# A change to a kernel

A Trainium2 kernel in raw Bass. Each change is traced through the code before it is run; then its result is given, and at the end why.

## The inputs

From the reference program:

~~~python
kernel_name = 'mk_decoder_preln_d1_seqx_r8_3325a3'
~~~

The reference program's inputs, by name, type and shape:

~~~text
x: float32 [4, 256, 256]
ctx_512: float32 [4, 256, 64]
mask_SxS2_bk1: bool [256, 256]
mask_BxS2_bf0: bool [4, 256]
L0_attn_q_w: float32 [256, 256]
L0_attn_q_b: float32 [256]
L0_attn_k_w: float32 [256, 256]
L0_attn_k_b: float32 [256]
L0_attn_v_w: float32 [256, 256]
L0_attn_v_b: float32 [256]
L0_attn_o_w: float32 [256, 256]
L0_attn_o_b: float32 [256]
L0_xattn_Wq: float32 [64, 64]
L0_xattn_bq: float32 [64]
L0_xattn_Wk: float32 [64, 64]
L0_xattn_bk: float32 [64]
L0_ffn_SU_ug: float32 [256]
L0_ffn_SU_dp: float32 [1024]
L0_ffn_Wscale_ug: float32 [2048]
L0_ffn_Wscale_dp: float32 [256]
L0_ffn_W_up: float32 [1024, 256]
L0_ffn_W_gate: float32 [1024, 256]
L0_ffn_W_down: float32 [256, 1024]
~~~

## The kernel

This version passes the check below. Parts that the changes do not touch are left out, as marked.

~~~python
import concourse.bass as bass
import numpy as np
from concourse import mybir
from contextlib import ExitStack
F32 = mybir.dt.float32
F32R = mybir.dt.float32r
BF16 = mybir.dt.bfloat16
U8 = mybir.dt.uint8
I32 = mybir.dt.int32
ALU = mybir.AluOpType
ACT = mybir.ActivationFunctionType
P = 128
BATCH, SEQ, HID = 4, 256, 256
CTX = 64
CTX1 = CTX + 1
HD = 16
HPB = P // HD
INTER = 1024
TOK = BATCH * SEQ
TILES = TOK // P
ST = SEQ // P
FB = HID // P
JB = INTER // P
WDP = 2
WDB = JB // WDP
STAGES = (JB - 1).bit_length()
CHUNK = 512
LN_EPS = 1e-5
Z_EPS = 1e-6
BANKS = 8
WARM, WARM_MORE = 8, 2
MASKED = 3.0e35
HIGHEST = 1.0e20
SW = P + HPB
X_AT = P + 2 * CTX1
RING = 4
ALONE = 2
PAIR = slice(ALONE, BATCH)
ROW_HI, ROW_LO, ROW_ONE, BIAS_ROWS = 0, 32, 64, 65
V_SUG, V_SUD, V_WSUG, V_COLS = 0, 2, 10, 26
K_COLS, Q_COLS = slice(0, HID), slice(HID, 2 * HID)
U_COLS = (slice(SEQ, 2 * SEQ), slice(2 * SEQ, 4 * SEQ))
UG_ORDER = (0, 2, 1, 3)
PASSES = ((0, 1, 0), (0, 0, 0), (1, 1, 0), (1, 0, 0), (0, 0, 1), (1, 0, 1))
X_PASSES = ((0, 0, 0), (1, 0, 0), (0, 1, 0), (1, 1, 0), (0, 0, 1), (1, 0, 1))
HEAD = (("mx", 0), ("u", 0), ("T1", 0), ("u", 1), ("K", 0), ("V", 0), ("Q", 0), ("T1", 1), ("SC", 0),
        ("ST", 0), ("K", 1), ("NUM", 0), ("V", 1), ("T1", 2), ("AT", 0), ("Q", 1), ("OUT", 0), ("ST", 1),
        ("K", 2), ("NUM", 1), ("V", 2), ("SC", 2), ("T1", 3), ("SC", 3), ("AT", 1), ("Q", 2), ("OUT", 1),
        ("ST", 2), ("SC", 1), ("T3", 0), ("K", 3), ("XH", 0), ("V", 3), ("Q", 3), ("NUM", 2), ("ST", 3),)
SIDE = {(0, 3): (("WD", 0), ("WD", 1), ("T3", 1), ("AT", 2),), (0, 4): (("WD", 2),),
        (0, 5): (("WD", 3), ("XH", 1), ("OUT", 2),), (0, 6): (("NUM", 3),), (0, JB): (("AT", 3),),
        (0, JB + 1): (("OUT", 3),), (1, 1): (("T3", 2),), (1, 6): (("T3", 3),), (1, 7): (("XH", 2),),
        (1, JB + 1): (("XH", 3),)}
def hadamard(n):
    h = np.ones((1, 1), np.float32)
    while h.shape[0] < n:
        h = np.block([[h, h], [h, -h]])
    return h.astype(np.float32)
def banks_of(group, i):
    return [(group, i, t) for t in range(2)] if group in ("NUM", "Y", "GG") else [(group, i, 0)]
def schedule():
    order = [g for name, i in HEAD for g in banks_of(name, i)]
    for b in range(ALONE):
        for j in range(JB):
            order += [("GU", JB * b + j, 0)]
            order += [g for name, i in SIDE.get((b, j), ()) for g in banks_of(name, i)]
        order += banks_of("Y", b)
        order += [g for j in (JB, JB + 1, JB + 2) for name, i in SIDE.get((b, j), ()) for g in banks_of(name, i)]
    for j in range(JB):
        order += banks_of("GG", j)
        order += [g for name, i in SIDE.get((ALONE, j), ()) for g in banks_of(name, i)]
    for b in range(ALONE, BATCH):
        order += banks_of("Y", b)
    return [g for g in order if g not in (("SC", 0, 0), ("SC", 1, 0))]
def decoder_kernel(nc, x_first, x, ctx_t, w_qkv, bias, w_o, w_ug, w_d, vec, row, row_wsd, mask, const, out):
    bank_of, turn_of = {}, {}
    for n, group in enumerate(schedule()):
        bank_of[group], turn_of[group] = n % (BANKS - 1), n // (BANKS - 1)
    for b in range(ST):
        bank_of["SC", b, 0], turn_of["SC", b, 0] = BANKS - 1, b
    stack = ExitStack()
    with stack:
        def sb(name, shape, dt=F32):
            return stack.enter_context(nc.sbuf_tensor(name, shape, dt))
        def sem(name):
            return stack.enter_context(nc.semaphore(name))
# ... lines 87 to 90 left out
        wqkv = watt[:, 0:6 * FB * HID].rearrange("p (l c f o) -> p l c f o", l=2, c=3, f=FB)
        wo = watt[:, 6 * FB * HID:].rearrange("p (l f o) -> p l f o", l=2, f=FB)
        mx = sb("mx", [CTX1, CTX1])
# ... lines 94 to 96 left out
        bias_r = sb("bias_r", [BIAS_ROWS, 2 * HID], F32R)
        ones = sb("ones", [BIAS_ROWS, HID], F32R)
# ... lines 99 to 110 left out
        neg1 = sb("neg1", [P, 1])
# ... lines 112 to 114 left out
        xT = sb("xT", [P, 2, 2, FB, SEQ], F32R)
        eq = sb("eq", [P, FB * SEQ])
        ek = sb("ek", [P, ST * HID])
# ... lines 118 to 120 left out
        kp = sb("kp", [P, 2, ST, HID])
        vx = sb("vx", [P, 2, ST * FB, SW])
# ... lines 123 to 154 left out
        qkv_raw = wd_b[:, 0:FB * 3, :].rearrange("p (c f) o -> p c f o", c=3)
        bias_raw = kvs[0:BIAS_ROWS, :, :].rearrange("p b e -> p (b e)")[:, 0:2 * HID]
        bytes_of = score[:, :, :].rearrange("p b s -> p (b s)").bitcast(U8)
        msum = bytes_of[:, 0:TILES * SEQ].rearrange("p (b i s) -> p b i s", b=BATCH, i=ST)
        mkey = bytes_of[:, TILES * SEQ:(TILES + BATCH) * SEQ].rearrange("p (b s) -> p b s", b=BATCH)
        mss = bytes_of[:, (TILES + BATCH) * SEQ:(TILES + BATCH + ST) * SEQ].rearrange("p (i s) -> p i s", i=ST)
        masks = bytes_of[:, TILES * SEQ:(TILES + BATCH + ST) * SEQ]
        bank = [stack.enter_context(nc.psum_tensor(f"bank{i}", [P, 512], F32)) for i in range(BANKS)]
        full = [sem(f"bank_full{i}") for i in range(BANKS)]
        read = [sem(f"bank_read{i}") for i in range(BANKS)]
        probs = bank[BANKS - 1]
        def B(name, i, t=0):
            return bank[bank_of[name, i, t]]
        def wait_full(eng, name, i, t=0):
            eng.wait_ge(full[bank_of[name, i, t]], turn_of[name, i, t] + 1)
        def read_of(name, i, t=0):
            return read[bank_of[name, i, t]]
        def wait_read(eng, name, i, t=0):
            eng.wait_ge(read[bank_of[name, i, t]], turn_of[name, i, t] + 1)
        loads = "x0 x1 x2 cst wk wv wq ctx bias vec row wsd mask wo wd ug0 ug1 ug2 ug3".split()
        ld = {n: sem("ld_" + n) for n in loads}
        st_out = [sem(f"st_out{t}") for t in range(TILES)]
        names = ("fills junk bias_zero ones "
                 "stats1 aggr1 nmean1 eps1 rstd1 xn1 nmr1 stats2 aggr2 eps2 rstd2 stats3 aggr3 nmean3 eps3 rstd3 nmr3 xn3 "
                 "w_hi w_lo0 w_lo1 w_lo2 bias_hi bias ctx_hi ctx_lo u_first u_hi wo_hi wo_lo msum mbias xb had_ready sc_up "
                 "ug_hi ug_lo fly pre_hi pre_lo wd wd_hi "
                 "xT_hi ek eq z_eps z_inv at_hi "
                 "sx logit prob rsum x2 "
                 "sug_neg mix_in mix_out mix_lo1 mix_lo2 mix_lo3 x3_hi xh_hi sg h_hi h_lo y_low h_hi2 h_lo2").split()
        s = {n: sem("s_" + n) for n in names}
        block = stack.enter_context(nc.Block())
        @block.sync
        def _(sp):
            sp.dma_start(first[:, 0:X_AT + ST * HID], x_first).then_inc(ld["x0"], 16)
            sp.dma_start(ctxT, ctx_t).then_inc(ld["ctx"], 16)
            sp.dma_start(qkv_raw[:, 0], w_qkv[0]).then_inc(ld["wk"], 16)
            sp.dma_start(qkv_raw[:, 1], w_qkv[1]).then_inc(ld["wv"], 16)
            sp.dma_start(xs[:, ST:2 * ST, :], x[0]).then_inc(ld["x1"], 16)
            sp.dma_start(qkv_raw[:, 2], w_qkv[2]).then_inc(ld["wq"], 16)
            sp.dma_start(masks, mask).then_inc(ld["mask"], 16)
            sp.dma_start(cst[:, :], const).then_inc(ld["cst"], 16)
            sp.dma_start(xs[:, 2 * ST:, :].rearrange("p (b i) d -> p b (i d)", b=BATCH - 2), x[1:].rearrange("b p i d -> p b (i d)")).then_inc(ld["x2"], 16)
            sp.dma_start(wd_a[:, :, :], w_d).then_inc(ld["wd"], 16)
            sp.dma_start(rows[:, 0:2, :], row).then_inc(ld["row"], 16)
            sp.dma_start(wo_raw, w_o).then_inc(ld["wo"], 16)
            sp.dma_start(vecs[:, :], vec).then_inc(ld["vec"], 16)
            for n, c in enumerate(UG_ORDER):
                if n == 2:
                    sp.wait_ge(s["ctx_lo"], 2)
                    wait_full(sp, "SC", 0)
                sp.dma_start(stage[n], w_ug[c]).then_inc(ld[f"ug{n}"], 16)
            sp.dma_start(rows[:, 2, :], row_wsd).then_inc(ld["wsd"], 16)
            for t in range(TILES):
                wait_read(sp, "Y", t // ST, t % ST)
                sp.dma_start(out[:, t, :], xs[:, t, :]).then_inc(st_out[t], 16)
            for t in range(TILES):
                sp.wait_ge(st_out[t], 16)
        @block.gpsimd
        def _(pool):
            g = nc.gpsimd
            def rstd_of(n, b):
                two = slice(2 * b, 2 * b + 2)
                pool.wait_ge(s[f"aggr{n}"], 2 * b + 2)
                g.tensor_scalar(veps[:, n - 1, two], mv[:, n - 1, two, 1], LN_EPS, 1.0, ALU.add, ALU.mult).then_inc(s[f"eps{n}"], 1)
                pool.wait_ge(s[f"eps{n}"], b + 1)
                g.tensor_tensor(rstd[:, n - 1, two], veps[:, n - 1, two], mhalf[:, 0:2], ALU.pow).then_inc(s[f"rstd{n}"], 1)
            def shift_of(n, b):
                two = slice(2 * b, 2 * b + 2)
                pool.wait_ge(s[f"rstd{n}"], b + 1)
                pool.wait_ge(s[f"nmean{n}"], b if n == 1 else b + 1)
                g.tensor_tensor(nmr[:, n - 1, two], nmean[:, n - 1, two], rstd[:, n - 1, two], ALU.mult).then_inc(s[f"nmr{n}"], 1)
            def ctx_lo(c):
                cols = U_COLS[c]
                pool.wait_ge(s["ctx_hi"], c + 1)
                g.tensor_tensor(ctxr[:, 1, cols], ctxT[:, cols], ctxr[:, 0, cols].bitcast(F32), ALU.subtract)\
                    .then_inc(s["ctx_lo"], 1)
            def w_lo(c):
                pool.wait_ge(s["w_hi"], c + 1)
                g.tensor_tensor(wqkv[:, 1, c], qkv_raw[:, c], wqkv[:, 0, c].bitcast(F32), ALU.subtract).then_inc(s[f"w_lo{c}"], 1)
            def wo_lo():
                pool.wait_ge(s["wo_hi"], 1)
                g.tensor_tensor(wo[:, 1, :, :], wo_raw, wo[:, 0, :, :].bitcast(F32), ALU.subtract).then_inc(s["wo_lo"], 1)
            def scale_up():
                pool.wait_ge(ld["vec"], 16)
                g.tensor_tensor(sc_up[:, :], vecs[:, V_WSUG:V_WSUG + JB], vecs[:, V_SUD:V_SUD + JB], ALU.mult).then_inc(s["sc_up"], 1)
            def mask_sum():
                pool.wait_ge(ld["mask"], 16)
                both, keys = msum.bitcast(I32), mkey.bitcast(I32)
                for i in range(ST):
                    g.tensor_tensor(both[:, :, i, :], mss[:, i:i + 1, :].bitcast(I32).to_broadcast([P, BATCH, SEQ // 4]),
                                    keys, ALU.add).then_inc(s["msum"], 1)
            def add_ob(b):
                if b == 0:
                    pool.wait_ge(ld["row"], 16)
                pool.wait_ge(s["xn1"], 2 * b + 2)
                two = slice(2 * b, 2 * b + 2)
                g.tensor_tensor(xs[:, two, :], xs[:, two, :], rows[:, 0:1, :].to_broadcast([P, ST, HID]), ALU.add)\
                    .then_inc(s["xb"], 1)
# ... lines 253 to 263 left out
            def ug_lo(n):
                c = UG_ORDER[n]
                pool.wait_ge(s["ug_hi"], n + 1)
                g.tensor_tensor(wug[:, 1, :, c * CHUNK:(c + 1) * CHUNK], stage[n],
                                wug[:, 0, :, c * CHUNK:(c + 1) * CHUNK].bitcast(F32), ALU.subtract).then_inc(s["ug_lo"], 1)
            def x3_lo(b):
                pool.wait_ge(s["x3_hi"], b + 1)
                g.tensor_tensor(x3T[:, b % 2, 1, :, :], mix[:, :, :], x3T[:, b % 2, 0, :, :].bitcast(F32), ALU.subtract)\
                    .then_inc(s[f"mix_lo{b}"], 1)
            def h_lo(n):
                pool.wait_ge(s["h_hi"], n + 1)
                g.tensor_tensor(hs[:, 1, n % JB, :], sg[:, n % RING, :], hs[:, 0, n % JB, :].bitcast(F32), ALU.subtract)\
                    .then_inc(s["h_lo"], 1)
            def h_lo_pair(j):
                for i, b in enumerate(range(ALONE, BATCH)):
                    pool.wait_ge(s["h_hi2"], 2 * j + i + 1)
                    g.tensor_tensor(hs_of[b][:, 1, j, :], sg2[:, j % RING, i, :], hs_of[b][:, 0, j, :].bitcast(F32),
                                    ALU.subtract).then_inc(s["h_lo2"], 1)
# ... lines 282 to 347 left out
        def _(act):
# ... lines 349 to 353 left out
            def table(function, n):
                a.activation(table_in[:, n:n + 1], neg1[:, :], function)
            def one_rows():
                a.mul(ones[:, :], neg1[0:BIAS_ROWS, :].to_broadcast([BIAS_ROWS, HID]), -1.0).then_inc(s["ones"], 1)
            def negate_mean(n, b):
                two = slice(2 * b, 2 * b + 2)
                act.wait_ge(s[f"aggr{n}"], 2 * b + 2)
                a.mul(nmean[:, n - 1, two], mv[:, n - 1, two, 0], -1.0).then_inc(s[f"nmean{n}"], 1)
            def ctx_hi(c):
                cols = U_COLS[c]
                act.wait_ge(ld["ctx"], 16)
                a.copy(ctxr[:, 0, cols], ctxT[:, cols]).then_inc(s["ctx_hi"], 1)
            def mask_bias():
                act.wait_ge(s["msum"], 2)
                a.mul(mbias[:, :, :].rearrange("p t s -> p (t s)"), bytes_of[:, 0:TILES * SEQ], MASKED).then_inc(s["mbias"], 1)
            def mx_copy():
                wait_full(act, "mx", 0)
                a.mul(mx[:, :], B("mx", 0)[0:CTX1, 0:CTX1], -float(CTX) ** -0.5).then_inc(read_of("mx", 0), 1)
            def u_copy():
                wait_full(act, "u", 0)
                a.copy(u_first, B("u", 0)[0:CTX1, 0:SEQ]).then_inc(s["u_first"], 1)
            def u_hi(c):
                wait_full(act, "u", c)
                cols = U_COLS[c]
                a.copy(ux[:, 0, cols], B("u", c)[0:CTX1, cols.start - c * 512:cols.stop - c * 512]).then_inc(s["u_hi"], 1)
            def wo_hi():
                act.wait_ge(ld["wo"], 16)
                a.copy(wo[:, 0, :, :], wo_raw).then_inc(s["wo_hi"], 1)
            def w_hi(name, c):
                act.wait_ge(ld[name], 16)
                a.copy(wqkv[:, 0, c], qkv_raw[:, c]).then_inc(s["w_hi"], 1)
            def bias_hi(cols):
                act.wait_ge(ld["bias"], 16)
                a.copy(bias_r[:, cols], bias_raw[:, cols]).then_inc(s["bias_hi"], 1)
            def normalise(n, b, into):
                act.wait_ge(s[f"nmr{n}"], b if n == 1 else b + 1)
                if b >= 2:
                    wait_full(act, "T1" if n == 1 else "T3", b - 2)
                if n == 3 and b == 0:
                    act.wait_ge(s["ug_lo"], 1)
                for i in range(ST):
                    t = ST * b + i
                    a.activation(into[:, b % 2, i, :], xs[:, t, :], ACT.Identity, bias=nmr[:, n - 1, t:t + 1],
                                 scale=rstd[:, n - 1, t:t + 1]).then_inc(s[f"xn{n}"], 1)
            def xT_hi(b):
                wait_full(act, "T1", b)
                if b >= 2:
                    wait_full(act, "Q", b - 2)
                a.copy(xT[:, b % 2, 0, :, :].rearrange("p f s -> p (f s)"), B("T1", b)[:, :]).then_inc(s["xT_hi"], 1)
            def score_evac(b):
                wait_full(act, "SC", b)
                a.copy(score[:, b - ST, :], B("SC", b)[:, :]).then_inc(read_of("SC", b), 1)
            def exp_k(b):
                wait_full(act, "K", b)
                if b:
                    wait_read(act, "K", b - 1)
                a.activation(ek[:, :], B("K", b)[:, :], ACT.Exp, bias=neg1[:, :]).then_inc(s["ek"], 1)
            def exp_q(b):
                wait_full(act, "Q", b)
                if b:
                    wait_read(act, "Q", b - 1)
                else:
                    wait_full(act, "SC", 0)
                a.activation(eq[:, :], B("Q", b)[:, :], ACT.Exp, bias=neg1[:, :]).then_inc(s["eq"], 1)
            def at_hi(b):
                wait_full(act, "AT", b)
                if b:
                    wait_full(act, "OUT", b - 1)
                a.copy(aT[:, 0, :, :].rearrange("p g s -> p (g s)"), B("AT", b)[:, :]).then_inc(s["at_hi"], 1)
            def hadamards():
                act.wait_ge(ld["cst"], 16)
                act.wait_ge(ld["vec"], 16)
                for k in range(FB):
                    a.activation(had_x[:, k, :], had, ACT.Copy, scale=vecs[:, V_SUG + k:V_SUG + k + 1]).then_inc(s["had_ready"], 1)
                act.wait_ge(s["had_ready"], 2)
                a.mul(had_x[:, 2, :], had_x[:, 1, :].bitcast(F32), -1.0)
                a.copy(had_d[:, :], had).then_inc(s["had_ready"], 1)
            def ug_hi(n):
                c = UG_ORDER[n]
                act.wait_ge(ld[f"ug{n}"], 16)
                a.copy(wug[:, 0, :, c * CHUNK:(c + 1) * CHUNK], stage[n]).then_inc(s["ug_hi"], 1)
            def prob(b):
                act.wait_ge(s["logit"], 2 * b + 2)
                for t in range(ST * b, ST * b + ST):
                    i = t % ST
                    a.activation(probs[:, i * SEQ:(i + 1) * SEQ], probs[:, i * SEQ:(i + 1) * SEQ], ACT.Exp, bias=low[:, t:t + 1], scale=-1.0,
                                 accum_out=row_sum[:, t:t + 1]).then_inc(s["prob"], 1)
            def negate_sug():
                act.wait_ge(ld["vec"], 16)
                a.mul(sug_neg[:, :], vecs[:, V_SUG + 1:V_SUG + 2], -1.0).then_inc(s["sug_neg"], 1)
            def mix_in(b):
                wait_full(act, "T3", b)
                if b >= 2:
                    act.wait_ge(s[f"mix_lo{b - 1}"], 1)
                else:
                    wait_read(act, "K", BATCH - 1)
                a.activation(mix[:, 0, :], B("T3", b)[:, 0:SEQ], ACT.Copy, scale=vecs[:, V_SUG:V_SUG + 1]).then_inc(s["mix_in"], 1)
            def x3_hi(b):
                if b == 0:
                    wait_full(act, "T3", b)
                else:
                    wait_read(act, "T3", b)
                if b >= 2:
                    wait_full(act, "XH", b - 2)
                src = mix[:, :, :].rearrange("p f s -> p (f s)") if b else B("T3", b)[:, :]
                a.copy(x3T[:, b % 2, 0, :, :].rearrange("p f s -> p (f s)"), src).then_inc(s["x3_hi"], 1)
            def xh_hi(b):
                wait_full(act, "XH", b)
                if b >= 2:
                    wait_full(act, "WD", WDB - 1)
                a.mul(xh[b][:, 0, :, :].rearrange("p f s -> p (f s)"), B("XH", b)[:, :], float(HID) ** -0.5)\
                    .then_inc(s["xh_hi"], 1)
            def pre_hi(n):
                part = slice(n * JB // 2, (n + 1) * JB // 2)
                act.wait_ge(s["fly"], 2 * STAGES)
                if n:
                    wait_full(act, "Q", BATCH - 1)
                a.copy(pre[n][:, 0, :, :], wd_b[:, part, :]).then_inc(s["pre_hi"], 1)
            def wd_hi(n):
                act.wait_ge(s["wd"], n + 1)
                a.mul(wdh[:, 0, WDP * n:WDP * (n + 1), :].rearrange("p j o -> p (j o)"), B("WD", n)[:, :],
                      float(INTER) ** -0.5).then_inc(s["wd_hi"], 1)
# ... lines 476 to 484 left out
            def h_hi(n):
                wait_read(act, "GU", n)
                if n == 0:
                    wait_full(act, "SC", 1)
                if n % JB == 0 and n:
                    wait_full(act, "Y", n // JB - 1, 1)
                a.copy(hs[:, 0, n % JB, :], sg[:, n % RING, :]).then_inc(s["h_hi"], 1)
            def silu_pair(j):
                wait_full(act, "GG", j, 0)
                if j >= RING:
                    act.wait_ge(s["h_lo2"], 2 * (j - RING) + 2)
                a.activation(sg2[:, j % RING, :, :].rearrange("p b s -> p (b s)"), B("GG", j, 0)[:, :], ACT.Silu,
                             scale=vecs[:, V_WSUG + JB + j:V_WSUG + JB + j + 1]).then_inc(read_of("GG", j, 0), 1)
            def h_hi_pair(j):
                wait_read(act, "GG", j, 1)
                if j == 0:
                    wait_full(act, "Y", ALONE - 1, 1)
                for i, b in enumerate(range(ALONE, BATCH)):
                    a.copy(hs_of[b][:, 0, j, :], sg2[:, j % RING, i, :]).then_inc(s["h_hi2"], 1)
            mx_copy()
            one_rows()
            w_hi('wk', 0)
            bias_hi(K_COLS)
            xT_hi(0)
            w_hi('wv', 1)
            bias_hi(Q_COLS)
            u_hi(0)
            w_hi('wq', 2)
            u_hi(1)
            exp_k(0)
            u_copy()
            negate_mean(1, 1)
# ... lines 517 to 627 left out
        def _(dve):
            v = nc.vector
            def ln_stats(n, b):
                two = slice(2 * b, 2 * b + 2)
                for t in range(2 * b, 2 * b + 2):
                    if n == 3:
                        dve.wait_ge(s["x2"], t + 1)
                    if n == 1:
                        dve.wait_ge(ld[f"x{min(b, 2)}"], 16)
                    v.bn_stats(st[:, n - 1, t, :], xs[:, t, :]).then_inc(s[f"stats{n}"], 1)
                for t in range(2 * b, 2 * b + 2):
                    dve.wait_ge(s[f"stats{n}"], t + 1)
                    v.bn_aggr(mv[:, n - 1, t, :], st[:, n - 1, t, :]).then_inc(s[f"aggr{n}"], 1)
            def normalise1(b):
                dve.wait_ge(s["rstd1"], b + 1)
                for t in range(ST * b, ST * b + ST):
                    v.tensor_scalar(xn[:, b % 2, t % ST, :], xs[:, t, :], mv[:, 0, t, 0:1], rstd[:, 0, t:t + 1],
                                    ALU.subtract, ALU.mult).then_inc(s["xn1"], 1)
            def bias_lo(n, cols):
                low_row = slice(ROW_LO, ROW_LO + 1)
                dve.wait_ge(s["bias_hi"], n + 1)
                v.tensor_tensor(bias_r[low_row, cols], bias_raw[low_row, cols], bias_r[low_row, cols].bitcast(F32), ALU.subtract)\
                    .then_inc(s["bias"], 1)
            def u_lo(c):
                dve.wait_ge(s["u_hi"], c + 1)
                cols = U_COLS[c]
                if c == 0:
                    dve.wait_ge(s["u_first"], 1)
                v.tensor_tensor(ux[:, 1, cols], B("u", c)[0:CTX1, cols.start - c * 512:cols.stop - c * 512],
                                ux[:, 0, cols].bitcast(F32), ALU.subtract).then_inc(read_of("u", c), 1)
            def wo_lo():
                dve.wait_ge(s["wo_hi"], 1)
                v.tensor_tensor(wo[:, 1, :, :], wo_raw, wo[:, 0, :, :].bitcast(F32), ALU.subtract).then_inc(s["wo_lo"], 1)
            def at_lo(b):
                dve.wait_ge(s["at_hi"], b + 1)
                v.tensor_tensor(aT[:, 1, :, :].rearrange("p g s -> p (g s)"), B("AT", b)[:, :],
                                aT[:, 0, :, :].rearrange("p g s -> p (g s)").bitcast(F32), ALU.subtract)\
                    .then_inc(read_of("AT", b), 1)
            def w_lo(c):
                dve.wait_ge(s["w_hi"], c + 1)
                v.tensor_tensor(wqkv[:, 1, c], qkv_raw[:, c], wqkv[:, 0, c].bitcast(F32), ALU.subtract).then_inc(s[f"w_lo{c}"], 1)
            def xT_lo(b):
                dve.wait_ge(s["xT_hi"], b + 1)
                v.tensor_tensor(xT[:, b % 2, 1, :, :].rearrange("p f s -> p (f s)"), B("T1", b)[:, :],
                                xT[:, b % 2, 0, :, :].rearrange("p f s -> p (f s)").bitcast(F32), ALU.subtract)\
                    .then_inc(read_of("T1", b), 1)
            def elu_k(b):
                dve.wait_ge(s["ek"], b + 1)
                if b >= 2:
                    wait_full(dve, "ST", b - 2)
                v.scalar_tensor_tensor(kp[:, b % 2, :, :].rearrange("p i d -> p (i d)"), ek[:, :], 1.0, B("K", b)[:, :],
                                       ALU.min, ALU.max).then_inc(read_of("K", b), 1)
            def v_add(b):
                wait_full(dve, "V", b)
                if b == 0:
                    dve.wait_ge(s["fills"], 2)
                    dve.wait_ge(ld["row"], 16)
                if b >= 2:
                    wait_full(dve, "ST", b - 2)
                v.tensor_tensor(vx[:, b % 2, :, 0:P].rearrange("p (i g) e -> p i g e", i=ST),
                                B("V", b)[:, :].rearrange("p (i g e) -> p i g e", i=ST, g=FB),
                                rows[:, 1:2, :].rearrange("p i (g e) -> p i g e", g=FB).to_broadcast([P, ST, FB, P]),
                                ALU.add).then_inc(read_of("V", b), 1)
            def elu_q(b):
                dve.wait_ge(s["eq"], b + 1)
                if b >= 2:
                    wait_full(dve, "NUM", b - 2, ST - 1)
                v.scalar_tensor_tensor(qT[:, b % 2, :, :], eq[:, :].rearrange("p (m s) -> p m s", m=FB), 1.0,
                                       B("Q", b)[:, :].rearrange("p (m s) -> p m s", m=FB),
                                       ALU.min, ALU.max).then_inc(read_of("Q", b), 1)
            def diagonal(b):
                wait_full(dve, "ST", b)
                v.tensor_tensor(kvs[:, b, :], B("ST", b)[:, 0:FB * SW], diag_mask, ALU.mult).then_inc(read_of("ST", b), 1)
            def num_of(b, i):
                return B("NUM", b, i)[:, 0:FB * SW].rearrange("p (g e) -> p g e", g=FB)
            def attend(b):
                for i in range(ST):
                    wait_full(dve, "NUM", b, i)
                    v.tensor_scalar(ze[:, b % 2, i, :].rearrange("p (g h) -> p g h", g=FB), num_of(b, i)[:, :, P:SW], Z_EPS, None,
                                    ALU.add).then_inc(s["z_eps"], 1)
                dve.wait_ge(s["z_eps"], 2 * b + 2)
                v.reciprocal(zi[:, b % 2, :, :], ze[:, b % 2, :, :]).then_inc(s["z_inv"], 1)
                dve.wait_ge(s["z_inv"], b + 1)
                if b >= 2:
                    wait_full(dve, "AT", b - 2)
                for i in range(ST):
                    v.tensor_tensor(at[:, b % 2, i, :].rearrange("p (g h d) -> p g h d", g=FB, d=HD),
                                    num_of(b, i)[:, :, 0:P].rearrange("p g (h d) -> p g h d", d=HD),
                                    zi[:, b % 2, i, :].rearrange("p (g h) -> p g h", g=FB).unsqueeze(3)
                                    .to_broadcast([P, FB, HPB, HD]), ALU.mult).then_inc(read_of("NUM", b, i), 1)
            def add_attn(b):
                wait_full(dve, "OUT", b)
                dve.wait_ge(s["xb"], b + 1)
                two = slice(2 * b, 2 * b + 2)
                v.tensor_tensor(xs[:, two, :], B("OUT", b)[:, :].rearrange("p (t d) -> p t d", t=ST), xs[:, two, :],
                                ALU.add).then_inc(read_of("OUT", b), 1)
                wait_read(dve, "OUT", b)
# ... lines 725 to 746 left out
            def softmax(b):
                two = slice(2 * b, 2 * b + 2)
                dve.wait_ge(s["prob"], 2 * b + 2)
                v.reciprocal(rsum[:, two], row_sum[:, two]).then_inc(s["rsum"], 1)
                dve.wait_ge(s["rsum"], b + 1)
                for t in range(2 * b, 2 * b + 2):
                    v.scalar_tensor_tensor(xs[:, t, :], probs[:, t % ST * SEQ:(t % ST + 1) * SEQ], rsum[:, t:t + 1], xs[:, t, :],
                                           ALU.mult, ALU.add).then_inc(s["x2"], 1)
# ... lines 755 to 758 left out
                v.scalar_tensor_tensor(mix[:, 1, :], B("T3", b)[:, SEQ:2 * SEQ], sug_neg[:, 0:1], mix[:, 0, :], ALU.mult, ALU.add)\
                    .then_inc(s["mix_out"], 1)
                v.scalar_tensor_tensor(mix[:, 0, :], B("T3", b)[:, SEQ:2 * SEQ], vecs[:, V_SUG + 1:V_SUG + 2], mix[:, 0, :],
                                       ALU.mult, ALU.add).then_inc(read_of("T3", b), 1)
# ... lines 763 to 768 left out
                v.tensor_tensor(x3T[:, b % 2, 1, :, :].rearrange("p f s -> p (f s)"), B("T3", b)[:, :],
                                x3T[:, b % 2, 0, :, :].rearrange("p f s -> p (f s)").bitcast(F32), ALU.subtract)\
                    .then_inc(read_of("T3", b), 1)
            def xh_lo(b):
                dve.wait_ge(s["xh_hi"], b + 1)
                v.scalar_tensor_tensor(xh[b][:, 1, :, :].rearrange("p f s -> p (f s)"), B("XH", b)[:, :], float(HID) ** -0.5,
                                       xh[b][:, 0, :, :].rearrange("p f s -> p (f s)").bitcast(F32), ALU.mult, ALU.subtract)\
                    .then_inc(read_of("XH", b), 1)
            def ctx_lo(c):
                cols = U_COLS[c]
                dve.wait_ge(s["ctx_hi"], c + 1)
                v.tensor_tensor(ctxr[:, 1, cols], ctxT[:, cols], ctxr[:, 0, cols].bitcast(F32), ALU.subtract)\
                    .then_inc(s["ctx_lo"], 1)
            def add_ob(b):
                if b == 0:
                    dve.wait_ge(ld["row"], 16)
                dve.wait_ge(s["xn1"], 2 * b + 2)
                two = slice(2 * b, 2 * b + 2)
                v.tensor_tensor(xs[:, two, :], xs[:, two, :], rows[:, 0:1, :].to_broadcast([P, ST, HID]), ALU.add)\
                    .then_inc(s["xb"], 1)
            def scale_up():
                dve.wait_ge(ld["vec"], 16)
                v.tensor_tensor(sc_up[:, :], vecs[:, V_WSUG:V_WSUG + JB], vecs[:, V_SUD:V_SUD + JB], ALU.mult).then_inc(s["sc_up"], 1)
            def pre_lo(n):
                part = slice(n * JB // 2, (n + 1) * JB // 2)
                dve.wait_ge(s["pre_hi"], n + 1)
                v.tensor_tensor(pre[n][:, 1, :, :], wd_b[:, part, :], pre[n][:, 0, :, :].bitcast(F32), ALU.subtract)\
                    .then_inc(s["pre_lo"], 1)
            def wd_scale(n):
                wait_full(dve, "WD", n)
                if n == 0:
                    dve.wait_ge(ld["wsd"], 16)
                w = B("WD", n)[:, :].rearrange("p (j o) -> p j o", o=HID)
                v.tensor_tensor(w, w, rows[:, 2:3, :].to_broadcast([P, WDP, HID]), ALU.mult).then_inc(s["wd"], 1)
            def wd_lo(n):
                dve.wait_ge(s["wd_hi"], n + 1)
                two = slice(WDP * n, WDP * (n + 1))
                v.scalar_tensor_tensor(wdh[:, 1, two, :].rearrange("p j o -> p (j o)"), B("WD", n)[:, :], float(INTER) ** -0.5,
                                       wdh[:, 0, two, :].rearrange("p j o -> p (j o)").bitcast(F32), ALU.mult, ALU.subtract)\
                    .then_inc(read_of("WD", n), 1)
            def hidden(n):
                dve.wait_ge(s["sg"], n + 1)
                if n == 0:
                    dve.wait_ge(s["sc_up"], 1)
                j = n % JB
                v.scalar_tensor_tensor(sg[:, n % RING, :], B("GU", n)[:, SEQ:2 * SEQ], sc_up[:, j:j + 1], sg[:, n % RING, :],
                                       ALU.mult, ALU.mult).then_inc(read_of("GU", n), 1)
            def hidden_pair(j):
                wait_full(dve, "GG", j, 1)
                wait_read(dve, "GG", j, 0)
                both = sg2[:, j % RING, :, :].rearrange("p b s -> p (b s)")
                v.scalar_tensor_tensor(both, B("GG", j, 1)[:, :], sc_up[:, j:j + 1], both, ALU.mult, ALU.mult)\
                    .then_inc(read_of("GG", j, 1), 1)
            def add_y(b):
                for i in range(ST):
                    t = ST * b + i
                    wait_full(dve, "Y", b, i)
                    if t < TILES - 1:
                        v.tensor_tensor(xs[:, t, :], B("Y", b, i)[:, HID:2 * HID], xs[:, t, :], ALU.add).then_inc(s["y_low"], 1)
                        dve.wait_ge(s["y_low"], t + 1)
                    v.tensor_tensor(xs[:, t, :], B("Y", b, i)[:, 0:HID], xs[:, t, :], ALU.add).then_inc(read_of("Y", b, i), 1)
            v.memset(bias_raw, 0.0).then_inc(s['bias_zero'], 1)
            ln_stats(1, 0)
            normalise1(0)
            w_lo(0)
            bias_lo(0, K_COLS)
            xT_lo(0)
            w_lo(1)
            ln_stats(1, 1)
            bias_lo(1, Q_COLS)
            w_lo(2)
            ln_stats(1, 2)
            u_lo(0)
            u_lo(1)
# ... lines 843 to 860 left out
            diagonal(1)
            times_score(0)
            logits(0)
            attend(1)
            elu_k(2)
            softmax(0)
            ln_stats(3, 0)
            at_lo(1)
            v_add(2)
            xT_lo(3)
            add_attn(1)
            ln_stats(2, 1)
            times_score(1)
            x3_lo(0)
            logits(1)
# ... lines 876 to 944 left out
            add_y(2)
            add_y(3)
        @block.tensor
        def _(pe):
            mm = nc.tensor.matmul
            def take(name, i, t=0):
                if turn_of[name, i, t]:
                    pe.wait_ge(read_of(name, i, t), turn_of[name, i, t])
                return B(name, i, t)
            def done(ins, name, i, t=0):
                ins.then_inc(full[bank_of[name, i, t]], 1)
            def warm(n):
                for _ in range(n):
                    mm(bank[BANKS - 1][:, :], junk[:, 0:P], junk, start=True, stop=True)
            def weights_product(_):
                dst = take("mx", 0)
                pe.wait_ge(ld["x0"], 16)
                done(mm(dst[0:CTX1, 0:CTX1], wx[:, CTX1:2 * CTX1], wx[:, 0:CTX1], start=True, stop=True), "mx", 0)
                warm(WARM_MORE)
            def project(c):
                if c == 0:
                    wait_read(pe, "mx", 0)
                    pe.wait_ge(ld["ctx"], 16)
                dst = take("u", c)
                done(mm(dst[0:CTX1, :], mx[:, :], ctxT[:, c * 512:(c + 1) * 512], start=True, stop=True), "u", c)
            def scores(b):
                if b == 0:
                    pe.wait_ge(s["u_first"], 1)
# ... lines 973 to 986 left out
            def turn(name, b, src):
                dst = take(name, b)
                for i in range(ST):
                    if name != "AT":
                        pe.wait_ge(s["xn" + name[1]], ST * b + i + 1)
                    for f in range(FB):
                        ins = nc.tensor.transpose(dst[:, f * SEQ + i * P:f * SEQ + (i + 1) * P], src[:, b % 2, i, f * P:(f + 1) * P],
                                                  ident)
                done(ins, name, b)
            def turn1(b):
                turn("T1", b, xn)
            def turn3(b):
                turn("T3", b, xn3)
            def kv_proj(name, b, c):
                dst = take(name, b)
                pe.wait_ge(s["xT_hi"], b + 1)
                if b == 0:
                    pe.wait_ge(s["w_hi"], c + 1)
                for i in range(ST):
                    into = dst[:, i * HID:(i + 1) * HID]
                    for n, (k, wa, xb) in enumerate(X_PASSES):
                        if b == 0 and i == 0 and wa:
                            pe.wait_ge(s[f"w_lo{c}"], 1)
                        if i == 0 and xb:
                            wait_read(pe, "T1", b)
                        ins = mm(into, xT[:, b % 2, xb, k, i * P:(i + 1) * P], wqkv[:, wa, c, k, :], start=(n == 0),
                                 stop=(name == "V" and n == len(X_PASSES) - 1))
                    if name == "K":
                        if b == 0 and i == 0:
                            pe.wait_ge(s["bias"], 1)
                            pe.wait_ge(s["ones"], 1)
                        ins = mm(into, ones[:, 0:P], bias_r[:, K_COLS], start=False, stop=True)
                done(ins, name, b)
            def k_proj(b):
                kv_proj("K", b, 0)
            def v_proj(b):
                kv_proj("V", b, 1)
            def q_proj(b):
                dst = take("Q", b)
                if b == 0:
                    pe.wait_ge(s["w_lo2"], 1)
                    pe.wait_ge(s["bias"], 2)
                wait_read(pe, "T1", b)
                for m in range(FB):
                    into = dst[:, m * SEQ:(m + 1) * SEQ]
                    for n, (k, wa, xb) in enumerate(PASSES):
                        mm(into, wqkv[:, wa, 2, k, m * P:(m + 1) * P], xT[:, b % 2, xb, k, :], start=(n == 0), stop=False)
                    ins = mm(into, bias_r[:, HID + m * P:HID + (m + 1) * P], ones[:, :], start=False, stop=True)
                done(ins, "Q", b)
            def state(b):
                wait_read(pe, "K", b)
                wait_read(pe, "V", b)
                dst = take("ST", b)
                for g in range(FB):
                    for i in range(ST):
                        ins = mm(dst[:, g * SW:(g + 1) * SW], kp[:, b % 2, i, g * P:(g + 1) * P], vx[:, b % 2, i * FB + g, :],
                                 start=(i == 0), stop=(i == ST - 1))
                done(ins, "ST", b)
# ... lines 1045 to 1053 left out
            def turn_at(b):
                for i in range(ST):
                    wait_read(pe, "NUM", b, i)
                turn("AT", b, at)
            def o_proj(b):
# ... lines 1059 to 1069 left out
            def w_down(n):
                pe.wait_ge(s["pre_lo"], n // 2 + 1)
                dst = take("WD", n)
                for part in range(2):
                    ins = mm(dst[:, :], had_d[:, :], pre[n // 2][:, part, WDP * (n % 2):WDP * (n % 2 + 1), :].rearrange("p n o -> p (n o)"),
                             start=(part == 0), stop=(part == 1))
                done(ins, "WD", n)
# ... lines 1077 to 1120 left out
            def high_products(dst, b, i, j):
                mm(dst[:, :].rearrange("p (l o) -> p l o", l=2), hs_of[b][:, 0, j, i * P:(i + 1) * P], wdh[:, :, j, :],
                   start=(j == 0), stop=(j == JB - 1))
            def low_product(dst, b, i, j):
                return mm(dst[:, 0:HID], hs_of[b][:, 1, j, i * P:(i + 1) * P], wdh[:, 0, j, :], start=False, stop=(j == JB - 1),
                          skip_group_check=True)
            def block_products(dst, b, i, j):
                for n, (wa, hb) in enumerate(((1, 0), (0, 0), (0, 1))):
                    ins = mm(dst[:, 0:HID], hs_of[b][:, hb, j, i * P:(i + 1) * P], wdh[:, wa, j, :],
                             start=(j == 0 and n == 0), stop=(j == JB - 1 and n == 2))
                return ins
# ... lines 1132 to 1182 left out
                for j in range(JB):
                    ins = low_product(dst[0], b, 0, j)
                done(ins, "Y", b, 0)
                for j in range(JB):
                    ins = block_products(dst[1], b, 1, j)
                done(ins, "Y", b, 1)
            steps = {"mx": weights_product, "u": project, "T1": turn1, "SC": scores, "K": k_proj, "V": v_proj, "Q": q_proj,
                     "ST": state, "NUM": numerator, "AT": turn_at, "OUT": o_proj, "T3": turn3, "XH": hadamard_x, "WD": w_down}
            pe.wait_ge(s["junk"], 1)
            warm(WARM)
            for name, i in HEAD:
                steps[name](i)
            for b in range(ALONE):
# ... lines 1196 to 1205 left out
def kernel(**inputs):
# ... lines 1207 to 1209 left out
    def blocks(w):
        return w.reshape(-1, P, w.shape[-1]).transpose(1, 0, 2)
    def columns(w):
        return w.reshape(-1, P).T
# ... lines 1214 to 1217 left out
    arrays = {
# ... lines 1219 to 1227 left out
        "row": np.tile(np.stack([a["L0_attn_o_b"], a["L0_attn_v_b"]]), (P, 1, 1)),
        "row_wsd": np.tile(a["L0_ffn_Wscale_dp"], (P, 1)),
        "mask": np.concatenate([np.tile(a["mask_BxS2_bf0"].reshape(1, -1), (P, 1)), blocks(a["mask_SxS2_bk1"]).reshape(P, -1)], 1),
# ... lines 1231 to 1234 left out
    for name, arr in arrays.items():
        arr = np.ascontiguousarray(arr)
        sent[f"in_{name}"] = arr
        args.append(nc.dram_tensor(f"in_{name}", arr.shape, mybir.dt.from_np(arr.dtype), kind="ExternalInput").ap())
    args.append(nc.dram_tensor("out_0", (P, TILES, HID), F32, kind="ExternalOutput").ap())
# ... lines 1240 to 1243 left out
~~~

## The check

Each version is built for the chip and then run in the instruction-level simulator with its race detector on. The run must end, and the outputs must be finite and agree with the reference within bounds. A version can fail by a data race, a semaphore race, a deadlock, NaN or inf, wrong values, a read of memory that it has not written, or a refusal by the build. The simulator fills memory that was never written with NaN and refuses most reads of bytes that still belong to an earlier tile.

## Change 1, to the kernel above

~~~diff
--- before.py
+++ after.py
@@ -43,10 +43,10 @@
 UG_ORDER = (0, 2, 1, 3)
 PASSES = ((0, 1, 0), (0, 0, 0), (1, 1, 0), (1, 0, 0), (0, 0, 1), (1, 0, 1))
 X_PASSES = ((0, 0, 0), (1, 0, 0), (0, 1, 0), (1, 1, 0), (0, 0, 1), (1, 0, 1))
-HEAD = (("mx", 0), ("u", 0), ("T1", 0), ("u", 1), ("K", 0), ("V", 0), ("Q", 0), ("T1", 1), ("SC", 0),
-        ("ST", 0), ("K", 1), ("NUM", 0), ("V", 1), ("T1", 2), ("AT", 0), ("Q", 1), ("OUT", 0), ("ST", 1),
-        ("K", 2), ("NUM", 1), ("V", 2), ("SC", 2), ("T1", 3), ("SC", 3), ("AT", 1), ("Q", 2), ("OUT", 1),
-        ("ST", 2), ("SC", 1), ("T3", 0), ("K", 3), ("XH", 0), ("V", 3), ("Q", 3), ("NUM", 2), ("ST", 3),)
+HEAD = (("mx", 0), ("u", 0), ("T1", 0), ("u", 1), ("KV", 0), ("Q", 0), ("T1", 1), ("SC", 0),
+        ("ST", 0), ("KV", 1), ("NUM", 0), ("T1", 2), ("AT", 0), ("Q", 1), ("OUT", 0), ("ST", 1),
+        ("KV", 2), ("NUM", 1), ("SC", 2), ("T1", 3), ("SC", 3), ("AT", 1), ("Q", 2), ("OUT", 1),
+        ("ST", 2), ("SC", 1), ("T3", 0), ("XH", 0), ("KV", 3), ("Q", 3), ("NUM", 2), ("ST", 3),)
 SIDE = {(0, 3): (("WD", 0), ("WD", 1), ("T3", 1), ("AT", 2),), (0, 4): (("WD", 2),),
         (0, 5): (("WD", 3), ("XH", 1), ("OUT", 2),), (0, 6): (("NUM", 3),), (0, JB): (("AT", 3),),
         (0, JB + 1): (("OUT", 3),), (1, 1): (("T3", 2),), (1, 6): (("T3", 3),), (1, 7): (("XH", 2),),
@@ -57,7 +57,7 @@
         h = np.block([[h, h], [h, -h]])
     return h.astype(np.float32)
 def banks_of(group, i):
-    return [(group, i, t) for t in range(2)] if group in ("NUM", "Y", "GG") else [(group, i, 0)]
+    return [(group, i, t) for t in range(2)] if group in ("NUM", "Y", "GG", "KV") else [(group, i, 0)]
 def schedule():
     order = [g for name, i in HEAD for g in banks_of(name, i)]
     for b in range(ALONE):
@@ -73,11 +73,16 @@
         order += banks_of("Y", b)
     return [g for g in order if g not in (("SC", 0, 0), ("SC", 1, 0))]
 def decoder_kernel(nc, x_first, x, ctx_t, w_qkv, bias, w_o, w_ug, w_d, vec, row, row_wsd, mask, const, out):
-    bank_of, turn_of = {}, {}
+    bank_of, turn_of, reads_before, before = {}, {}, {}, {}
+    last, reads = {}, [0] * BANKS
     for n, group in enumerate(schedule()):
-        bank_of[group], turn_of[group] = n % (BANKS - 1), n // (BANKS - 1)
+        b = n % (BANKS - 1)
+        bank_of[group], turn_of[group] = b, n // (BANKS - 1)
+        before[group], last[b] = last.get(b), group
+        reads_before[group] = reads[b]
+        reads[b] += group[0] != "KV"
     for b in range(ST):
-        bank_of["SC", b, 0], turn_of["SC", b, 0] = BANKS - 1, b
+        bank_of["SC", b, 0], turn_of["SC", b, 0], reads_before["SC", b, 0] = BANKS - 1, b, b
     stack = ExitStack()
     with stack:
         def sb(name, shape, dt=F32):
@@ -159,18 +164,26 @@
         mkey = bytes_of[:, TILES * SEQ:(TILES + BATCH) * SEQ].rearrange("p (b s) -> p b s", b=BATCH)
         mss = bytes_of[:, (TILES + BATCH) * SEQ:(TILES + BATCH + ST) * SEQ].rearrange("p (i s) -> p i s", i=ST)
         masks = bytes_of[:, TILES * SEQ:(TILES + BATCH + ST) * SEQ]
-        bank = [stack.enter_context(nc.psum_tensor(f"bank{i}", [P, 512], F32)) for i in range(BANKS)]
+        psum = stack.enter_context(nc.psum_tensor("bank", [P, BANKS, 512], F32))
+        bank = [psum[:, i, :] for i in range(BANKS)]
         full = [sem(f"bank_full{i}") for i in range(BANKS)]
         read = [sem(f"bank_read{i}") for i in range(BANKS)]
         probs = bank[BANKS - 1]
         def B(name, i, t=0):
             return bank[bank_of[name, i, t]]
+        def both(i, c):
+            first_bank = bank_of["KV", i, 0]
+            assert bank_of["KV", i, 1] == first_bank + 1
+            return psum[:, first_bank:first_bank + 2, c * HID:(c + 1) * HID]
         def wait_full(eng, name, i, t=0):
             eng.wait_ge(full[bank_of[name, i, t]], turn_of[name, i, t] + 1)
         def read_of(name, i, t=0):
             return read[bank_of[name, i, t]]
         def wait_read(eng, name, i, t=0):
-            eng.wait_ge(read[bank_of[name, i, t]], turn_of[name, i, t] + 1)
+            if name == "KV":
+                eng.wait_ge(s["vx"], i + 1)
+            else:
+                eng.wait_ge(read[bank_of[name, i, t]], reads_before[name, i, t] + 1)
         loads = "x0 x1 x2 cst wk wv wq ctx bias vec row wsd mask wo wd ug0 ug1 ug2 ug3".split()
         ld = {n: sem("ld_" + n) for n in loads}
         st_out = [sem(f"st_out{t}") for t in range(TILES)]
@@ -178,7 +191,7 @@
                  "stats1 aggr1 nmean1 eps1 rstd1 xn1 nmr1 stats2 aggr2 eps2 rstd2 stats3 aggr3 nmean3 eps3 rstd3 nmr3 xn3 "
                  "w_hi w_lo0 w_lo1 w_lo2 bias_hi bias ctx_hi ctx_lo u_first u_hi wo_hi wo_lo msum mbias xb had_ready sc_up "
                  "ug_hi ug_lo fly pre_hi pre_lo wd wd_hi "
-                 "xT_hi ek eq z_eps z_inv at_hi "
+                 "xT_hi ek kp vx eq z_eps z_inv at_hi "
                  "sx logit prob rsum x2 "
                  "sug_neg mix_in mix_out mix_lo1 mix_lo2 mix_lo3 x3_hi xh_hi sg h_hi h_lo y_low h_hi2 h_lo2").split()
         s = {n: sem("s_" + n) for n in names}
@@ -186,8 +199,8 @@
         @block.sync
         def _(sp):
             sp.dma_start(first[:, 0:X_AT + ST * HID], x_first).then_inc(ld["x0"], 16)
+            sp.dma_start(qkv_raw[:, 0], w_qkv[0]).then_inc(ld["wk"], 16)
             sp.dma_start(ctxT, ctx_t).then_inc(ld["ctx"], 16)
-            sp.dma_start(qkv_raw[:, 0], w_qkv[0]).then_inc(ld["wk"], 16)
             sp.dma_start(qkv_raw[:, 1], w_qkv[1]).then_inc(ld["wv"], 16)
             sp.dma_start(xs[:, ST:2 * ST, :], x[0]).then_inc(ld["x1"], 16)
             sp.dma_start(qkv_raw[:, 2], w_qkv[2]).then_inc(ld["wq"], 16)
@@ -404,10 +417,11 @@
                 wait_full(act, "SC", b)
                 a.copy(score[:, b - ST, :], B("SC", b)[:, :]).then_inc(read_of("SC", b), 1)
             def exp_k(b):
-                wait_full(act, "K", b)
+                for i in range(ST):
+                    wait_full(act, "KV", b, i)
                 if b:
-                    wait_read(act, "K", b - 1)
-                a.activation(ek[:, :], B("K", b)[:, :], ACT.Exp, bias=neg1[:, :]).then_inc(s["ek"], 1)
+                    act.wait_ge(s["kp"], b)
+                a.activation(ek[:, :].rearrange("p (i d) -> p i d", i=ST), both(b, 0), ACT.Exp, bias=neg1[:, :]).then_inc(s["ek"], 1)
             def exp_q(b):
                 wait_full(act, "Q", b)
                 if b:
@@ -446,7 +460,7 @@
                 if b >= 2:
                     act.wait_ge(s[f"mix_lo{b - 1}"], 1)
                 else:
-                    wait_read(act, "K", BATCH - 1)
+                    act.wait_ge(s["kp"], BATCH)
                 a.activation(mix[:, 0, :], B("T3", b)[:, 0:SEQ], ACT.Copy, scale=vecs[:, V_SUG:V_SUG + 1]).then_inc(s["mix_in"], 1)
             def x3_hi(b):
                 if b == 0:
@@ -501,13 +515,13 @@
                     wait_full(act, "Y", ALONE - 1, 1)
                 for i, b in enumerate(range(ALONE, BATCH)):
                     a.copy(hs_of[b][:, 0, j, :], sg2[:, j % RING, i, :]).then_inc(s["h_hi2"], 1)
+            w_hi('wk', 0)
             mx_copy()
             one_rows()
-            w_hi('wk', 0)
             bias_hi(K_COLS)
+            bias_hi(Q_COLS)
+            w_hi('wv', 1)
             xT_hi(0)
-            w_hi('wv', 1)
-            bias_hi(Q_COLS)
             u_hi(0)
             w_hi('wq', 2)
             u_hi(1)
@@ -675,19 +689,20 @@
                 dve.wait_ge(s["ek"], b + 1)
                 if b >= 2:
                     wait_full(dve, "ST", b - 2)
-                v.scalar_tensor_tensor(kp[:, b % 2, :, :].rearrange("p i d -> p (i d)"), ek[:, :], 1.0, B("K", b)[:, :],
-                                       ALU.min, ALU.max).then_inc(read_of("K", b), 1)
+                v.scalar_tensor_tensor(kp[:, b % 2, :, :], ek[:, :].rearrange("p (i d) -> p i d", i=ST), 1.0, both(b, 0),
+                                       ALU.min, ALU.max).then_inc(s["kp"], 1)
             def v_add(b):
-                wait_full(dve, "V", b)
+                for i in range(ST):
+                    wait_full(dve, "KV", b, i)
                 if b == 0:
                     dve.wait_ge(s["fills"], 2)
                     dve.wait_ge(ld["row"], 16)
                 if b >= 2:
                     wait_full(dve, "ST", b - 2)
                 v.tensor_tensor(vx[:, b % 2, :, 0:P].rearrange("p (i g) e -> p i g e", i=ST),
-                                B("V", b)[:, :].rearrange("p (i g e) -> p i g e", i=ST, g=FB),
+                                both(b, 1).rearrange("p i (g e) -> p i g e", g=FB),
                                 rows[:, 1:2, :].rearrange("p i (g e) -> p i g e", g=FB).to_broadcast([P, ST, FB, P]),
-                                ALU.add).then_inc(read_of("V", b), 1)
+                                ALU.add).then_inc(s["vx"], 1)
             def elu_q(b):
                 dve.wait_ge(s["eq"], b + 1)
                 if b >= 2:
@@ -832,8 +847,8 @@
             normalise1(0)
             w_lo(0)
             bias_lo(0, K_COLS)
+            w_lo(1)
             xT_lo(0)
-            w_lo(1)
             ln_stats(1, 1)
             bias_lo(1, Q_COLS)
             w_lo(2)
@@ -948,8 +963,8 @@
         def _(pe):
             mm = nc.tensor.matmul
             def take(name, i, t=0):
-                if turn_of[name, i, t]:
-                    pe.wait_ge(read_of(name, i, t), turn_of[name, i, t])
+                if before[name, i, t]:
+                    wait_read(pe, *before[name, i, t])
                 return B(name, i, t)
             def done(ins, name, i, t=0):
                 ins.then_inc(full[bank_of[name, i, t]], 1)
@@ -997,30 +1012,24 @@
                 turn("T1", b, xn)
             def turn3(b):
                 turn("T3", b, xn3)
-            def kv_proj(name, b, c):
-                dst = take(name, b)
+            def kv_proj(b):
                 pe.wait_ge(s["xT_hi"], b + 1)
                 if b == 0:
-                    pe.wait_ge(s["w_hi"], c + 1)
-                for i in range(ST):
-                    into = dst[:, i * HID:(i + 1) * HID]
+                    pe.wait_ge(s["w_hi"], 2)
+                for i in range(ST):
+                    dst = take("KV", b, i)
                     for n, (k, wa, xb) in enumerate(X_PASSES):
                         if b == 0 and i == 0 and wa:
-                            pe.wait_ge(s[f"w_lo{c}"], 1)
+                            pe.wait_ge(s["w_lo0"], 1)
+                            pe.wait_ge(s["w_lo1"], 1)
                         if i == 0 and xb:
                             wait_read(pe, "T1", b)
-                        ins = mm(into, xT[:, b % 2, xb, k, i * P:(i + 1) * P], wqkv[:, wa, c, k, :], start=(n == 0),
-                                 stop=(name == "V" and n == len(X_PASSES) - 1))
-                    if name == "K":
-                        if b == 0 and i == 0:
-                            pe.wait_ge(s["bias"], 1)
-                            pe.wait_ge(s["ones"], 1)
-                        ins = mm(into, ones[:, 0:P], bias_r[:, K_COLS], start=False, stop=True)
-                done(ins, name, b)
-            def k_proj(b):
-                kv_proj("K", b, 0)
-            def v_proj(b):
-                kv_proj("V", b, 1)
+                        mm(dst.rearrange("p (c o) -> p c o", c=2), xT[:, b % 2, xb, k, i * P:(i + 1) * P],
+                           wqkv[:, wa, 0:2, k, :], start=(n == 0), stop=(n == len(X_PASSES) - 1))
+                    if b == 0 and i == 0:
+                        pe.wait_ge(s["bias"], 1)
+                        pe.wait_ge(s["ones"], 1)
+                    done(mm(dst[:, 0:HID], ones[:, 0:P], bias_r[:, K_COLS], start=False, stop=True, skip_group_check=True), "KV", b, i)
             def q_proj(b):
                 dst = take("Q", b)
                 if b == 0:
@@ -1034,8 +1043,8 @@
                     ins = mm(into, bias_r[:, HID + m * P:HID + (m + 1) * P], ones[:, :], start=False, stop=True)
                 done(ins, "Q", b)
             def state(b):
-                wait_read(pe, "K", b)
-                wait_read(pe, "V", b)
+                pe.wait_ge(s["kp"], b + 1)
+                wait_read(pe, "KV", b)
                 dst = take("ST", b)
                 for g in range(FB):
                     for i in range(ST):
@@ -1186,7 +1195,7 @@
                 for j in range(JB):
                     ins = block_products(dst[1], b, 1, j)
                 done(ins, "Y", b, 1)
-            steps = {"mx": weights_product, "u": project, "T1": turn1, "SC": scores, "K": k_proj, "V": v_proj, "Q": q_proj,
+            steps = {"mx": weights_product, "u": project, "T1": turn1, "SC": scores, "KV": kv_proj, "Q": q_proj,
                      "ST": state, "NUM": numerator, "AT": turn_at, "OUT": o_proj, "T3": turn3, "XH": hadamard_x, "WD": w_down}
             pe.wait_ge(s["junk"], 1)
             warm(WARM)
~~~

### Trace

1. Hunks in the diff's order.
 - `HEAD`: `K` and `V` merge into `KV`. `V` 1 and `V` 2 move forward, and `XH` 0 now precedes `KV` 3.
 - `banks_of`: `KV` takes two banks.
 - Bank tables: adds `before` and `reads_before`. The `SC` 0/1 entries get `reads_before` but no `before`.
 - PSUM: one `[P, 8, 512]` tensor. `both(i, c)` views two adjacent banks. `wait_read` of `KV` waits on `s["vx"]`.
 - Semaphores `kp` and `vx` are new.
 - Sync: the `wk` load goes before `ctx`.
 - ACT: `exp_k` reads both banks and waits on `kp`; `mix_in` waits on `kp`; the early calls are reordered.
 - DVE: `elu_k` and `v_add` read `both` and increment `kp` and `vx`; `w_lo(1)` goes before `xT_lo(0)`.
 - PE: `take` waits for the previous group of the bank; `kv_proj` is fused to N=512; `state` waits on `kp` and `vx`.

2. Bank numbers, n mod 7, from the new `HEAD` without `SC` 0 and 1: mx 0→0, u0 1→1, T1_0 2→2, u1 3→3, KV0 4,5→4,5, Q0 6→6, T1_1 7→0, ST0 8→1, KV1 9,10→2,3, NUM0 11,12→4,5, T1_2 13→6, AT0 14→0, Q1 15→1, OUT0 16→2, ST1 17→3, KV2 18,19→4,5, NUM1 20,21→6,0, SC2 22→1, T1_3 23→2, SC3 24→3, AT1 25→4, Q2 26→5, OUT1 27→6, ST2 28→0, T3_0 29→1, XH0 30→2, KV3 31,32→3,4, Q3 33→5, NUM2 34,35→6,0, ST3 36→1. The pairs are (4,5), (2,3), (4,5), (3,4), so the assert in `both` holds each time. The head still has 37 entries, so later banks do not shift.

3. Read counts. Bank 4 carries KV0, NUM0,0, KV2,0, AT1, KV3,1. `reads[b] += group[0] != "KV"` gives `reads_before` 1 for AT1, so its read wait asks for 2. The increments are `read_of("NUM", 0, 0)` and `read_of("AT", 1)`, which makes 2. `full` still counts every group: AT1 has turn 25 // 7 = 3 and waits for 4, met by KV0,0, NUM0,0, KV2,0, AT1. The counting is consistent.

4. Does the fused matmul compute the same values? The moving operand `wqkv[:, wa, 0:2, k, :]` is [128, 2, 256], 512 columns. The output is one whole bank, K in columns 0:256 and V in 256:512. The Trainium skill's page on PSUM limits a matmul output to one bank of 512 fp32 and says `first_mm` clears the bank's bits. Only n=0 has `start`, so the five later passes accumulate, and the bias product with `start=False` adds to columns 0:256. `skip_group_check=True` is on that product, as in `low_product`. The values hold.

5. Operands of `exp_k`, `elu_k`, `v_add`. `both(b, 0)` is [128, 2, 256] with a step of 512 along the same partition. Each instruction has one PSUM tensor input; the others are SBUF. `kp[:, b % 2, :, :]` is [128, 2, 256], and `both(b, 1)` splits to [128, 2, 2, 128], matching `vx` and the broadcast. The name `both` is rebound only locally in `mask_sum` and `hidden_pair`. Shapes close.

6. Does `vx` alone show that the K half was read? `elu_k` increments `kp`, and `v_add` follows it on DVE where printed, for b=2. The skill describes VectorE as strict FIFO with the next operation held behind the pipeline drain; that is not a data-visibility fence, but the concern here is a finished PSUM read, and `state` separately waits `s["kp"], b + 1`. ACT's read is covered through `ek`. The calls for b=0, 1, 3 lie in left-out lines, so their order is not established.

7. Start of the run. `kv_proj(0)` waits for `xT_hi` 1, `w_hi` 2, `w_lo0`, `w_lo1`, the read of T1_0, `bias` 1 and `ones` 1. ACT issues `w_hi('wk')`, `mx_copy`, `one_rows`, both `bias_hi`, `w_hi('wv')`, `xT_hi(0)`. `mx_copy` needs only x0 and warm-up work on PE. DVE issues `w_lo(0)`, `bias_lo(0)`, `w_lo(1)`, `xT_lo(0)`. PE does mx, u0, T1_0, u1 without needing any of these except `mx_copy`. No cycle appears. KV1,1 in bank 3 follows u1, released by `u_lo(1)`, which is printed before the DVE gap.

8. `take` for `SC`: `before["SC", 0, 0]` does not exist, because `schedule()` filters it out. Would `scores` ask for it? The body of `scores` is left out, so nothing is concluded.

9. Each group now waits for its bank's previous group, so the middle trips need checking against DVE order. KV2,0 and KV2,1 follow NUM0, released by `attend(0)`. NUM1,0 follows T1_2 in bank 6. NUM1,1 follows AT0. SC2 follows Q1, T1_3 follows OUT0, SC3 follows ST1, released by `diagonal(1)`, printed early. None of these previous groups has its release placed, in the printed lines, behind its own consumer.

10. AT1, bank 4. PE runs `turn("AT", 1, at)`, whose first line is `dst = take(name, b)`. `before["AT", 1, 0]` is `("KV", 2, 0)`, so PE executes `eng.wait_ge(s["vx"], i + 1)` with i=2: vx ≥ 3. The third `vx` increment comes from `v_add(2)`.

 DVE order as printed and untouched by the diff: `attend(1)`, `elu_k(2)`, `softmax(0)`, `ln_stats(3, 0)`, `at_lo(1)`, `v_add(2)`. `at_lo(1)` starts with `dve.wait_ge(s["at_hi"], b + 1)`, that is at_hi ≥ 2. The second `at_hi` increment comes from ACT's `at_hi(1)`, which first does `wait_full(act, "AT", b)` for AT1: full[4] ≥ 4. The fourth increment there is `done(ins, "AT", 1)`, after the transposes that PE has not started.

 The chain is PE `take("AT", 1)` → `v_add(2)` → `at_lo(1)` → `at_hi(1)` → AT1 full → PE. It closes on itself.

11. Can another increment break the cycle? `vx` rises only in `v_add`, with `v_add(0)` and `v_add(1)` giving 2. full[4] has three earlier groups, giving 3. `at_hi(0)` gives 1. None reaches its threshold. Before the change, n=18 in bank 4 was K2 alone, released by `elu_k(2)` ahead of `at_lo(1)`; V2 was n=21 in bank 0. The merge put V2's data in the bank AT1 needs while its reader stayed behind `at_lo(1)`.

12. Remaining places: `mix_in` waiting kp ≥ 4 equals the old read of K3; `exp_k(b)` waiting kp ≥ b protects `ek`. Both agree with the four `elu_k` increments, but the run does not get as far as the fourth.

13. Weighing: the cycle of step 10 rests on printed lines and constant thresholds, so it holds on every schedule. The missing `before` key would come earlier, but only if unseen `scores` lines call `take` for SC 0 or 1. No data fault was found ahead of the stop. The forecast is a deadlock with PE waiting at AT 1, DVE at `at_lo(1)` and ACT at or before `at_hi(1)`.

Verdict before the run: it deadlocks (chance of passing: 3 in 100).

### Result

The version deadlocked.

~~~text
DeadlockException: Deadlock detected!
simulate(): machine quiescent with 23 timeline(s) still parked — deadlock:
  core 0 I-1240: parked on SemWait { wait: SyncWait { sync_type: semaphore, id: 192, ant_name: Some("s_vx"), wait_mode: sem_ge_imm, wait_value: Some(3), wait_reg: None }, receive_overhead_ns: 29 }
  core 0 I-164: parked on SemWait { wait: SyncWait { sync_type: semaphore, id: 160, ant_name: Some("s_nmean3"), wait_mode: sem_ge_imm, wait_value: Some(1), wait_reg: None }, receive_overhead_ns: 35 }
[cut]
~~~

## Trying a fix

Step 10 found this fault. The cut message's `I-1240` waits for `s_vx` at 3, matching `take` of `AT` 1 and the absent third increment. The repair here runs `v_add(2)` before `at_lo(1)` on DVE, and keeps it after `elu_k(2)`, because the wait on `vx` stands for both reads.

~~~diff
--- before.py
+++ after.py
@@ -881,6 +881,6 @@
             softmax(0)
             ln_stats(3, 0)
+            v_add(2)
             at_lo(1)
-            v_add(2)
             xT_lo(3)
             add_attn(1)
~~~

`v_add(2)` needs only both `KV` 2 banks and `ST` 0 full, all issued by PE before `AT` 1, so the third `vx` arrives and `at_lo(1)` can follow. `Q` 2 in bank 5 gets the same release. No count or buffer changes. The risk is what the stop hid: `XH` 0 now precedes `KV` 3, so a left-out ACT or DVE order with `exp_k(3)` or `elu_k(3)` ahead of the `x3` work would lock again. Chance of passing: 82 in 100.

The patched version passed the check.

The pass confirms that this one swap ends the deadlock, and that the partly left-out order of the `x3` work, `exp_k(3)` and `elu_k(3)`, which the forecast could only name as a risk, does not lock; the patched version was not run on a chip. The patch cures the fault and keeps the fused `KV` product. It adds no wait, but `at_lo(1)` now queues behind `v_add(2)`. The printed code shows no second place to mend.

## Why change 1 failed

The rule comes from the code: an in-order engine must not wait on a release that sits behind work needing its own next output. Before the change, K 2 alone held bank 4, and `elu_k(2)` released it ahead of `at_lo(1)`; V 2 was in bank 0.

The same semaphore waits and in-order streams would hang a chip too (not run).

The trace in hindsight. Steps 10 and 11 decided it, and both hold. A recount gives 37 head entries, `AT` 1 at group 25 in bank 4, and the old `V` 2 at group 21 in bank 0. Step 8 left open the missing `before` key for `SC` 0 and 1; the program reached simulation, so no such lookup failed. Step 6 left open the order of `elu_k` and `v_add` for b = 0, 1 and 3; the pass of the patched version agrees with a sound order there, though it does not print it. The trace named no second fault, and the run of the patched version showed none.

To carry over. When two results are merged into shared PSUM banks released by the later reader, find each bank's next group and check that this reader precedes, on its own engine, every instruction that waits, directly or through another engine, for that next group or for work queued behind it.
